# A change to a kernel

A Trainium2 kernel in raw Bass. Each change is traced through the code before it is run; then its result is given, and at the end why.

## The inputs

From the reference program:

~~~python
kernel_name = 'mk_prb_d1_jaxref_r4_551a56'
~~~

The reference program's inputs, by name, type and shape:

~~~text
L0_attn_x: float32 [8, 1024, 512]
L0_attn_Wq: float32 [256, 512]
L0_attn_Wk: float32 [256, 512]
L0_attn_Wv: float32 [512, 512]
L0_attn_Wog: float32 [512, 512]
L0_attn_Wig: float32 [8, 512]
L0_attn_big: float32 [8]
L0_attn_Wfg: float32 [8, 512]
L0_attn_bfg: float32 [8]
L0_attn_gamma: float32 [8, 64]
L0_attn_Wout: float32 [512, 512]
L0_ffn_w_gate: float32 [2048, 512]
L0_ffn_w_up: float32 [2048, 512]
L0_ffn_w_down: float32 [512, 2048]
~~~

## The kernel

This version passes the check below. Parts that the changes do not touch are left out, as marked.

~~~python
from contextlib import ExitStack
import concourse.bass as bass
from concourse import mybir
ALU = mybir.AluOpType
ACT = mybir.ActivationFunctionType
AX = mybir.AxisListType
F32 = mybir.dt.float32
F32R = mybir.dt.float32r
F16 = mybir.dt.float16
BF16 = mybir.dt.bfloat16
I32 = mybir.dt.int32
P = 128
D = 512
KC = D // P
BATCH, SEQ = 8, 1024
BLOCK = 256
NCH = BLOCK // P
NB = BATCH * SEQ // BLOCK
PER_SEQ = SEQ // BLOCK
NH, DQ, DV = 8, 32, 64
NG = 2
HG = NH // NG
assert HG == KC
VW = DV + 2
GW = HG * VW
HID = 2048
NJ = HID // P
GR = 40
G_LOW = 64
NU = 2 * NH * DQ
XS = 2.0 ** 8
WS = 2.0 ** 14
HS = 2.0 ** -50
OS = 2.0 ** 10
QKS = 2.0 ** 5
CAP = 15.0
LN_EPS, EPS = 1e-5, 1e-6
USES = (["gates", "q", "k", "v0", "v1", "ffn0", "ffn1", "ffn2", "ffn3", "wT", "ffn4", "wbc", "kT", "ffn5", "o0",
         "ffn6", "st0", "ffn7", "ffn8", "st1", "ffn9", "ffn10", "st2", "ffn11", "hoT0", "ffn12", "st3", "o1",
         "ffn13", "att0", "ffn14", "ffn15", "hoT1", "xT0", "xT1", "att1"])
NUSE = len(USES)
assert NUSE % 3 == 0
def bank_no(name):
    return USES.index(name) % 3
def uses_of(b, before=NUSE):
    return len(USES[b:before:3])
AFTER = {j: [] for j in range(NJ)}
# ... lines 48 to 54 left out
AFTER[8] = ["es2", "pv1", "center0"]
AFTER[9] = ["scale0", "xn1"]
AFTER[10] = ["heads0", "es3", "pv2"]
AFTER[11] = ["hoT0"]
AFTER[12] = ["pv3", "o1", "center1"]
AFTER[13] = ["att0", "scale1"]
AFTER[14] = ["heads1"]
AFTER[15] = ["hoT1", "xT0", "xT1"]
UNIT_IN = {j + 1: int(step[-1]) for j in AFTER for step in AFTER[j] if step.startswith("pv")}
SLOT = 2048
GCOLS = KC * GR
SLOTS = {"qk": 0, "v": 1, "o": 2, "out": 3, "g": 4, "u": 8, "d": 12}
PARTS = {"gates": 1, "qk": 1, "v": 1, "o": 1, "out": 1, "g": 4, "u": 4, "d": 4}
WNAMES = list(PARTS)
NS = len(WNAMES)
NSLOT = 16
GROUPS = [["gates", "qk", "v"], ["g"], ["u"], ["d"], ["o"], ["out"]]
POOL_LOW = [("qk", 0), ("v", 0), ("g", 0), ("g", 2), ("u", 0)]
PE_LOW = [("g", 1), ("g", 3), ("u", 1)]
def pieces(names):
    return [(n, k) for n in names for k in range(PARTS[n])]
ORDER = pieces(n for names in GROUPS for n in names)
NPIECES = len(ORDER)
def low_done(piece):
    before = ORDER[:ORDER.index(piece) + 1]
    for own in (POOL_LOW, PE_LOW):
        if piece in own:
            return len([p_ for p_ in before if p_ in own])
    return len([p_ for p_ in before if p_ not in POOL_LOW and p_ not in PE_LOW])
START = 1
DVE_OWN = 58
class Count:
    def __init__(self, sem, per):
        self.sem, self.per, self.k = sem, per, 0
    def step(self, ins):
        self.k += 1
        ins.then_inc(self.sem, 1)
    def settle(self, eng, i):
        eng.wait_ge(self.sem, i * self.per + self.k)
    def close(self):
        assert self.k == self.per, (self.k, self.per)
def mlstm_mlp_kernel(nc, x, w_dram, gate_bias, gamma, out):
    ctx = ExitStack()
    with ctx:
        def sb(name, shape, dt):
            return ctx.enter_context(nc.sbuf_tensor(name, shape, dt))
        def pb(name):
            return ctx.enter_context(nc.psum_tensor(name, [P, 512], F32))
        def sem(name):
            return ctx.enter_context(nc.semaphore(name))
        slots = sb("weights", [P, NSLOT, 2, SLOT], F16)
        w_gates = sb("parts_gates", [P, KC, P], F16)
        def in_slot(name):
            return slots[:, SLOTS[name], :, :]
# ... lines 109 to 112 left out
        w_g = slots[:, SLOTS["g"]:SLOTS["g"] + KC, :, :]
        w_u = slots[:, SLOTS["u"]:SLOTS["u"] + KC, :, :]
        w_d = slots[:, SLOTS["d"]:SLOTS["d"] + 4, :, :].rearrange("p s h (j f) -> p s h j f", j=4)
        ident = sb("ident", [P, P], F32)
        spread = sb("spread", [P, NG, P], F32R)
        diag = sb("diag", [P, NH], F32)
        own_head = sb("own_head", [P, GW], F32)
        restart = sb("restart", [NH, BLOCK], F32)
        keep = sb("keep", [P, NB + 1], F32)
        ones = sb("ones", [NH, P], F32)
        amax = sb("amax", [P, NPIECES], F32)
        amax_own = sb("amax_own", [P, NS], F32)
        amax_row = sb("amax_row", [NH, NS], F32)
        amax_diag = sb("amax_diag", [NH, NS], F32)
        amax_all = sb("amax_all", [P, NS], F32)
        amax_out = sb("amax_out", [P, KC], F32)
        out_scale = sb("out_scale", [P, KC], F32)
        minus_one = sb("minus_one", [P, P], F16)
        scale_diag = {n: sb(f"scale_{n}", [P, P], F32) for n in ("g", "u")}
        pow2 = sb("pow2", [P, NS], F32)
        wscale = sb("wscale", [P, NS], F32)
        unscale = sb("unscale", [P, NS + 4], F32)
        bias = sb("bias", [GR, 1], F32)
        gam = sb("gam", [P, KC], F32)
        half_pow = sb("half_pow", [P, NH], F32)
        begun = sb("begun", [1, 16], F32)
        ln_eps = sb("ln_eps", [P, NCH], F32)
        xs = sb("xs", [P, NCH], F32)
        minus_xs = sb("minus_xs", [P, NCH], F32)
        sc = {n: i for i, n in enumerate(WNAMES)}
        xt = sb("xt", [P, KC, 2, BLOCK], F16)
        we_r = sb("we_r", [GR, BLOCK], F32R)
        pair_r = sb("pair_r", [P, NH, P], F16)
        pair_l = sb("pair_l", [P, BLOCK], F16)
        sizes = [("qs", 512), ("qi", 512), ("kf", 512), ("kt", 512),
                 ("v", NCH * NH * VW), ("to", 512), ("pm", 1024), ("lf", 256), ("ip", 256), ("bc", 256),
                 ("mm", 256), ("upd", GW), ("num", NH * VW),
# ... lines 150 to 161 left out
        def in_arena(n):
            return arena[:, n * SLOT:(n + 1) * SLOT]
        def as_f32(n):
            return slots[:, n, :, :].rearrange("p h n -> p (h n)").bitcast(F32)
# ... lines 166 to 197 left out
        HB = 3
# ... lines 199 to 216 left out
        w_max_all = sem("w_max_all")
        w_diag = sem("w_diag")
        w_low_full = sem("w_low_full")
        w_split_act = sem("w_split_act")
# ... lines 221 to 228 left out
        pool_set = sem("pool_set")
        ready_set = sem("ready_set")
        first_xt = sem("first_xt")
        x_loaded = sem("x_loaded")
# ... lines 233 to 258 left out
        num_ready = sem("num_ready")
        state_ready = sem("state_ready")
        centered = sem("centered")
        squared = sem("squared")
# ... lines 263 to 274 left out
        def high(name, k):
            return w_gates[:, :, 0:GR] if name == "gates" else slots[:, SLOTS[name] + k, 0, :]
        def low(name, k):
            return w_gates[:, :, G_LOW:G_LOW + GR] if name == "gates" else slots[:, SLOTS[name] + k, 1, :]
        def staged(name, k):
            w = stage[name, k]
            return w.rearrange("p (k f) -> p k f", k=KC) if name == "gates" else w
        def wait_split(eng, name, k):
            n = low_done((name, k))
            if (name, k) in POOL_LOW:
                eng.wait_ge(w_split_pool, n)
            elif (name, k) in PE_LOW:
                eng.wait_ge(w_split_act, n)
            else:
                eng.wait_ge(w_split, n)
        low_banks = (*work, o_bank)
        def bank(name):
            return work[bank_no(name)]
        def free_of(name):
            return work_free[bank_no(name)]
        def wait_bank(eng, i, name):
            n, b = USES.index(name), bank_no(name)
            eng.wait_ge(work_free[b], START + i * uses_of(b) + uses_of(b, n))
        def wait_full(eng, i, name):
            eng.wait_ge(work_full, i * NUSE + USES.index(name) + 1)
        def wait_drained(eng, i, name):
            b = bank_no(name)
            eng.wait_ge(work_free[b], START + i * uses_of(b) + uses_of(b, USES.index(name)) + 1)
        block = ctx.enter_context(nc.Block())
        x_blocks = x.rearrange("(i c p) d -> i p c d", c=NCH, p=P)
        out_blocks = out.rearrange("(i c p) d -> i p c d", c=NCH, p=P)
        @block.sync
        def _(sp):
# ... lines 308 to 310 left out
            for n, k in ORDER:
                if (n, k) == ("d", 3):
                    wait_split(sp, "qk", 0)
                if n == "out":
                    wait_split(sp, "v", 0)
                step = GCOLS if n == "gates" else SLOT
                sp.dma_start(stage[n, k], w_dram[n][:, k * step:(k + 1) * step]).then_inc(w_loaded[n, k], 16)
            with sp.Fori(0, NB) as i:
                sp.wait_ge(res_copied, NCH * (i + 1))
                sp.dma_start(xin, x_blocks[bass.ds((i + 1) % NB, 1), :, :, :]).then_inc(x_loaded, 16)
                sp.wait_ge(res_done, START + NCH * (i + 1))
                sp.dma_start(out_blocks[bass.ds(i, 1), :, :, :], res).then_inc(out_stored, 16)
            sp.wait_ge(x_loaded, 16 * (NB + 1))
            sp.wait_ge(out_stored, START + 16 * NB)
        @block.gpsimd
        def _(pool):
            g = nc.gpsimd
            own_k = [0]
            def link(ins):
                own_k[0] += 1
                ins.then_inc(pool_set, 1)
                pool.wait_ge(pool_set, own_k[0])
            def norm_factors(i, own):
                own.step(g.tensor_tensor(rstd, mean_var[:, :, 1], ln_eps[:, :], ALU.add))
                own.settle(pool, i)
                own.step(g.tensor_tensor(rstd, rstd, half_pow[:, 0:NCH], ALU.pow))
                own.settle(pool, i)
                own.step(g.tensor_tensor(shift, rstd, minus_xs[:, :], ALU.mult))
                own.settle(pool, i)
                own.step(g.tensor_tensor(rstd, rstd, xs[:, :], ALU.mult))
                g.tensor_tensor(shift, shift, mean_var[:, :, 0], ALU.mult).then_inc(factors_ready, 1)
            link(g.memset(ident[:, :], 0.0))
            link(g.affine_select(out=ident[:, :], in_=ident[:, :], compare_op=ALU.not_equal, fill=1.0, base=0,
                                 pattern=[[-1, P]], channel_multiplier=1))
            link(g.memset(ones[:, :], 1.0))
# ... lines 346 to 368 left out
            def pool_low(n, k):
                pool.wait_ge(w_hi, ORDER.index((n, k)) + 1)
                g.tensor_tensor(low(n, k), staged(n, k), high(n, k), ALU.subtract).then_inc(w_split_pool, 1)
# ... lines 372 to 394 left out
            for n, started in enumerate((*work_free, out_stored, res_done, exp_done, p_ready, num_ready, ho_ready,
                                         state_ready)):
                g.memset(begun[0:1, n:n + 1], 0.0).then_inc(started, START)
            wait_split(pool, "out", 0)
            link(g.memset(v[:, :, :, DV:DV + 1], 1.0))
            g.memset(v[:, :, :, DV + 1:VW], 0.0).then_inc(ready_set, 1)
            pool.wait_ge(ready_set, 1)
            with pool.Fori(0, NB) as i:
                own = Count(pool_own, 8)
                def pair(c):
                    g.tensor_tensor(pair_r[0:GR, :, :],
                                    uhl[0:GR, c * P:(c + 1) * P].unsqueeze(1).broadcast_to((GR, NH, P)),
                                    diag[0:GR, :].unsqueeze(2).broadcast_to((GR, NH, P)),
                                    ALU.mult).then_inc(pair_ready, 1)
                pool.wait_ge(parts_ready, i + 1)
                pair(0)
                for j in range(NJ):
# ... lines 412 to 414 left out
                    for step in AFTER[j]:
                        if step.startswith("es"):
                            k = int(step[-1])
                            pool.wait_ge(exp_done, START + i * 4 + k + 1)
                            own.step(g.tensor_tensor(begun[0:1, 15:16], half_pow[0:1, 0:1], half_pow[0:1, 1:2],
                                                     ALU.add))
# ... lines 421 to 434 left out
        def _(act):
            s = nc.scalar
            def high_part(n, k):
                if n == "u":
                    wait_split(act, "g", k)
                elif n == "d":
                    wait_split(act, "u", k)
                elif n == "out":
                    wait_split(act, "o", 0)
                w, scale = staged(n, k), wscale[:, sc[n]:sc[n] + 1]
                if (n, k) in POOL_LOW:
                    s.activation(w, w, ACT.Copy, scale=scale).then_inc(w_in_place, 1)
                    act.wait_ge(w_in_place, low_done((n, k)))
                    s.activation(high(n, k), w, ACT.Copy).then_inc(w_hi, 1)
                elif n == "out":
                    for c in range(KC):
                        part = slice(c * D, (c + 1) * D)
                        s.activation(high(n, k)[:, part], w[:, part], ACT.Copy,
                                     scale=out_scale[:, c:c + 1]).then_inc(w_hi, 1)
                else:
                    s.activation(high(n, k), w, ACT.Copy, scale=scale).then_inc(w_hi, 1)
            def low_from_pe(n, k):
                act.wait_ge(w_low_full, low_done((n, k)))
                for c in range(KC):
                    ins = s.activation(low(n, k)[:, c * D:(c + 1) * D], low_banks[c][:, :], ACT.Copy)
                ins.then_inc(w_split_act, 1)
            def x_high(i, c, src):
                s.activation(xt[:, :, 0, c * P:(c + 1) * P], src.rearrange("p (k t) -> p k t", k=KC),
                             ACT.Copy).then_inc(xt_hi, 1)
            def norm_x(i, c):
                act.wait_ge(factors_ready, i + 1)
                s.activation(xn[:, c, :], xin[:, c, :], ACT.Identity, bias=shift[:, c:c + 1],
                             scale=rstd[:, c:c + 1]).then_inc(xn_ready, 1)
            for c in range(NCH):
                norm_x(0, c)
                act.wait_ge(first_xt, c + 1)
                x_high(0, c, (e_bank, s_bank)[c][:, :])
            for r, names in enumerate(GROUPS):
                act.wait_ge(w_scaled, r + 2 if names == ["out"] else r + 1)
                for n, k in pieces(names):
                    high_part(n, k)
                    if (n, k) == ("g", 2):
                        low_from_pe("g", 1)
                    elif (n, k) == ("u", 0):
                        low_from_pe("g", 3)
                    elif (n, k) == ("u", 2):
                        low_from_pe("u", 1)
            act.wait_ge(w_unscaled, 1)
            act.wait_ge(ready_set, 1)
            with act.Fori(0, NB) as i:
                own = Count(act_own, 2)
                wait_full(act, i, "gates")
                s.activation(lf[0:GR, :], bank("gates")[G_LOW:G_LOW + GR, 0:BLOCK], ACT.Copy).then_inc(gates_low, 1)
                wait_drained(act, i, "gates")
                own.step(s.activation(tg[0:GR, :], lf[0:GR, :], ACT.Tanh, bias=bias[:, 0:1],
                                      scale=unscale[0:GR, 0:1]))
                own.settle(act, i)
                own.step(s.activation(lf[0:NH, :], tg[32:32 + NH, :], ACT.Exp, scale=-CAP))
                own.settle(act, i)
                s.activation(lf[0:NH, :], lf[0:NH, :], ACT.Ln, bias=1.0).then_inc(log_f_ready, 1)
                wait_full(act, i, "q")
                s.activation(at["qs"], bank("q")[:, :], ACT.Copy,
                             scale=unscale[:, NS:NS + 1]).then_inc(free_of("q"), 1)
                wait_full(act, i, "k")
                s.activation(at["kf"], bank("k")[:, :], ACT.Copy,
                             scale=unscale[:, sc["qk"]:sc["qk"] + 1]).then_inc(free_of("k"), 1)
                wait_drained(act, i, "k")
                s.activation(qp[:, 0, :, :], qs, ACT.Copy, scale=unscale[:, NS + 2:NS + 3]).then_inc(qk_hi, 1)
                s.activation(kp[:, 0, :, :], kf, ACT.Copy, scale=unscale[:, NS + 2:NS + 3]).then_inc(qk_hi, 1)
                for c in range(NCH):
                    wait_full(act, i, f"v{c}")
                    s.activation(v[:, c, :, 0:DV], bank(f"v{c}")[:, :].rearrange("p (h e) -> p h e", h=NH), ACT.Copy,
                                 scale=unscale[:, sc["v"]:sc["v"] + 1]).then_inc(free_of(f"v{c}"), 1)
                act.wait_ge(out_stored, START + 16 * i)
                act.wait_ge(x_loaded, 16 * (i + 1))
                for c in range(NCH):
                    s.activation(res[:, c, :], xin[:, c, :], ACT.Copy).then_inc(res_copied, 1)
                for j in range(NJ):
# ... lines 513 to 515 left out
                    s.activation(tt[:, j % 2, :], bank(f"ffn{j}")[:, 0:BLOCK], ACT.Tanh,
                                 scale=unscale[:, sc["g"]:sc["g"] + 1]).then_inc(tanh_done, 1)
                    wait_drained(act, i, f"ffn{j}")
                    s.activation(hh[:, j % HB, 0, :], tt[:, j % 2, :], ACT.Copy).then_inc(h_hi, 1)
# ... lines 520 to 522 left out
                    for step in AFTER[j]:
                        k = int(step[-1]) if step[-1].isdigit() else 0
                        if step == "wT":
                            wait_full(act, i, "wT")
# ... lines 527 to 532 left out
                        elif step in ("o0", "o1"):
                            wait_full(act, i, step)
                            act.wait_ge(ho_ready, START + i * NCH + k)
                            s.activation(to, bank(step)[:, :], ACT.Tanh,
                                         scale=unscale[:, sc["o"]:sc["o"] + 1]).then_inc(free_of(step), 1)
                        elif step.startswith("pv"):
                            act.wait_ge(pv_full, i * 4 + k + 1)
                            act.wait_ge(ho_ready, START + i * NCH + k // 2)
                            s.activation(num[:, HG * (k % 2):HG * (k % 2) + HG, :],
                                         o_bank[:, 0:GW].rearrange("p (h e) -> p h e", h=HG),
# ... lines 543 to 557 left out
        def _(dve):
            d = nc.vector
            k = [0]
            def link(ins):
                k[0] += 1
                ins.then_inc(dve_set, 1)
                dve.wait_ge(dve_set, k[0])
            def maximum(n, k):
                dve.wait_ge(w_loaded[n, k], 16)
                c = ORDER.index((n, k))
                if n == "out":
                    link(d.tensor_reduce(amax_out[:, :], stage[n, k].rearrange("p (k f) -> p k f", k=KC), AX.X,
                                         ALU.max, apply_absolute_value=True))
                    link(d.tensor_tensor(amax_out[:, :], amax_out[:, :], gam[:, :], ALU.mult))
                    link(d.tensor_reduce(amax[:, c:c + 1], amax_out[:, :], AX.X, ALU.max, apply_absolute_value=True))
                    return
                link(d.tensor_reduce(amax[:, c:c + 1], stage[n, k], AX.X, ALU.max, apply_absolute_value=True))
            def own_maximum(r):
                names = GROUPS[r]
                c, a = ORDER.index((names[0], 0)), sc[names[0]]
                if PARTS[names[0]] > 1:
                    ins = d.tensor_reduce(amax_own[:, a:a + 1], amax[:, c:c + PARTS[names[0]]], AX.X, ALU.max)
                else:
                    ins = d.tensor_copy(amax_own[:, a:a + len(names)], amax[:, c:c + len(names)])
                ins.then_inc(w_max, 1)
            def row_maximum(r):
                n = len(GROUPS[r])
                dve.wait_ge(w_turned, r + 1)
                row = d.tensor_reduce(amax_row[0:n, r:r + 1], acc[0][0:n, r % 4 * P:r % 4 * P + P], AX.X, ALU.max)
                if n == 1:
                    row.then_inc(w_max_row, 1)
                else:
                    link(row)
                    d.tensor_scalar(amax_diag[0:n, 0:n], ident[0:n, 0:n], amax_row[0:n, r:r + 1], None,
                                    ALU.mult).then_inc(w_max_row, 1)
            def scales(r):
                n = len(GROUPS[r])
                a = sc[GROUPS[r][0]]
                b = a + n
                dve.wait_ge(w_max_all, r + 1)
                link(d.tensor_scalar(amax_all[:, a:b], acc[1][:, 8 * r:8 * r + n], 1e-30, None, ALU.max))
                link(d.tensor_scalar(pow2[:, a:b].bitcast(I32), amax_all[:, a:b].bitcast(I32), 0x7F800000, None,
                                     ALU.bitwise_and))
                link(d.reciprocal(wscale[:, a:b], pow2[:, a:b]))
                d.tensor_scalar(wscale[:, a:b], wscale[:, a:b], WS, None, ALU.mult).then_inc(w_scaled, 1)
                dve.wait_ge(w_scaled, r + 1)
            def low_part(n, k):
                dve.wait_ge(w_hi, ORDER.index((n, k)) + 1)
                if n == "out":
                    for c in range(KC):
                        part = slice(c * D, (c + 1) * D)
                        dve.wait_ge(w_hi, ORDER.index((n, k)) + 1 + c)
                        ins = d.scalar_tensor_tensor(out=low(n, k)[:, part], in0=staged(n, k)[:, part],
                                                     scalar=out_scale[:, c:c + 1], in1=high(n, k)[:, part],
                                                     op0=ALU.mult, op1=ALU.subtract)
                    ins.then_inc(w_split, 1)
                    return
                d.scalar_tensor_tensor(out=low(n, k), in0=staged(n, k), scalar=wscale[:, sc[n]:sc[n] + 1],
                                       in1=high(n, k), op0=ALU.mult, op1=ALU.subtract).then_inc(w_split, 1)
            def scale_on_diagonal(n):
                d.tensor_scalar(scale_diag[n][:, :], ident[:, :], wscale[:, sc[n]:sc[n] + 1], None,
                                ALU.mult).then_inc(w_diag, 1)
            def stats(step):
                for c in range(NCH):
                    step(d.bn_stats(bn6[:, c, :], xin[:, c, :]))
            def means():
                for c in range(NCH):
                    d.bn_aggr(mean_var[:, c, :], bn6[:, c, :]).then_inc(stats_ready, 1)
            def x_low(i, c, src, done):
                dve.wait_ge(xt_hi, NCH * i + c + 1)
                d.tensor_tensor(xt[:, :, 1, c * P:(c + 1) * P], src.rearrange("p (k t) -> p k t", k=KC),
                                xt[:, :, 0, c * P:(c + 1) * P], ALU.subtract).then_inc(done, 1)
            back = 1.0 / (XS * WS)
            def factor(name, f):
                link(d.tensor_scalar(unscale[:, sc[name]:sc[name] + 1], pow2[:, sc[name]:sc[name] + 1], f, None,
                                     ALU.mult))
            dve.wait_ge(x_loaded, 16)
            stats(link)
            means()
            dve.wait_ge(consts, 1)
            maximum("gates", 0)
            maximum("qk", 0)
            maximum("v", 0)
            own_maximum(0)
            maximum("g", 0)
            row_maximum(0)
            for c in range(NCH):
                x_low(0, c, (e_bank, s_bank)[c][:, :], xt_ready)
            scales(0)
            maximum("g", 1)
            low_part("gates", 0)
            maximum("g", 2)
            maximum("g", 3)
            own_maximum(1)
            for name, f in (("gates", back / CAP), ("qk", back), ("v", back)):
                factor(name, f)
            row_maximum(1)
            link(d.tensor_scalar(unscale[:, NS:NS + 1], unscale[:, sc["qk"]:sc["qk"] + 1], float(DQ) ** -0.5, None,
                                 ALU.mult))
            link(d.tensor_scalar(unscale[:, NS + 2:NS + 3], wscale[:, sc["qk"]:sc["qk"] + 1], QKS / WS, None,
                                 ALU.mult))
            scales(1)
            link(d.tensor_scalar(minus_one[:, :], ident[:, :], -1.0, None, ALU.mult))
            scale_on_diagonal("g")
            maximum("u", 0)
            maximum("u", 1)
            maximum("u", 2)
            maximum("u", 3)
            own_maximum(2)
            link(d.tensor_scalar(unscale[:, NS + 3:NS + 4], pow2[:, sc["qk"]:sc["qk"] + 1], 1.0 / QKS, None,
                                 ALU.mult))
            link(d.tensor_tensor(unscale[:, NS + 3:NS + 4], unscale[:, NS + 3:NS + 4], unscale[:, NS + 3:NS + 4],
                                 ALU.mult))
            row_maximum(2)
            dve.wait_ge(small_loaded, 32)
            link(d.tensor_scalar(bias[:, :], bias[:, :], 1.0 / CAP, None, ALU.mult))
            factor("g", back / 2)
            scales(2)
            scale_on_diagonal("u")
            maximum("d", 0)
            maximum("d", 1)
            maximum("d", 2)
            maximum("d", 3)
            own_maximum(3)
            link(d.tensor_tensor(unscale[:, NS + 1:NS + 2], pow2[:, sc["g"]:sc["g"] + 1],
                                 pow2[:, sc["u"]:sc["u"] + 1], ALU.mult))
            row_maximum(3)
            maximum("o", 0)
            own_maximum(4)
            scales(3)
            row_maximum(4)
            link(d.tensor_tensor(unscale[:, NS + 1:NS + 2], unscale[:, NS + 1:NS + 2],
                                 pow2[:, sc["d"]:sc["d"] + 1], ALU.mult))
            link(d.tensor_scalar(unscale[:, NS + 1:NS + 2], unscale[:, NS + 1:NS + 2], 2.0 ** 5 / WS, None,
                                 ALU.mult))
            maximum("out", 0)
            own_maximum(5)
            scales(4)
            factor("o", back / 2)
            row_maximum(5)
            low_part("u", 2)
            scales(5)
            d.tensor_scalar(out_scale[:, :], gam[:, :], wscale[:, sc["out"]:sc["out"] + 1], None,
                            ALU.mult).then_inc(w_scaled, 1)
            dve.wait_ge(w_scaled, len(GROUPS) + 1)
            d.tensor_scalar(unscale[:, sc["out"]:sc["out"] + 1], pow2[:, sc["out"]:sc["out"] + 1],
                            1.0 / (WS * OS * 2), None, ALU.mult).then_inc(w_unscaled, 1)
            low_part("u", 3)
            for n in range(4):
                low_part("d", n)
            low_part("o", 0)
            low_part("out", 0)
            dve.wait_ge(w_unscaled, 1)
            dve.wait_ge(ready_set, 1)
            def add_mlstm(i, c):
                wait_full(dve, i, f"att{c}")
                dve.wait_ge(res_copied, i * NCH + c + 1)
                d.scalar_tensor_tensor(out=res[:, c, :], in0=bank(f"att{c}")[:, :],
                                       scalar=unscale[:, sc["out"]:sc["out"] + 1], in1=res[:, c, :],
                                       op0=ALU.mult, op1=ALU.add).then_inc(free_of(f"att{c}"), 1)
            with dve.Fori(0, NB) as i:
                own = Count(dve_own, DVE_OWN)
                def stack(h):
                    rows = slice(h * DQ, (h + 1) * DQ)
                    for n, (q_part, k_part) in enumerate(((0, 0), (1, 0), (0, 1))):
                        to_ = slice((h + n) % HG * DQ, ((h + n) % HG + 1) * DQ)
                        d.tensor_copy(qq[to_, :, h, :], qp[rows, q_part, :, :]).then_inc(stacks_ready, 1)
                        d.tensor_copy(kk[to_, :, h, :], kp[rows, k_part, :, :]).then_inc(stacks_ready, 1)
                dve.wait_ge(gates_low, i + 1)
                d.tensor_tensor(lf[0:GR, :], bank("gates")[0:GR, 0:BLOCK], lf[0:GR, :],
                                ALU.add).then_inc(free_of("gates"), 1)
                dve.wait_ge(log_f_ready, i + 1)
                own.step(d.tensor_scalar(lf[0:NH, :], lf[0:NH, :], -1.0, None, ALU.mult))
                own.step(d.tensor_scalar(ip[0:NH, :], tg[0:NH, :], CAP, None, ALU.mult))
                own.settle(dve, i)
                own.step(d.tensor_tensor_scan(bc[0:NH, :], restart[:, :], lf[0:NH, :], 0.0, ALU.mult, ALU.add))
# ... lines 734 to 739 left out
                for c in range(NCH):
                    span, end = slice(c * P, (c + 1) * P), c * P + P - 1
                    prev = m_carry if c == 0 else mm[0:NH, c * P - 1:c * P]
                    own.step(d.tensor_scalar(wr[0:NH, span], uu[0:NH, span], prev, -1.0, ALU.subtract, ALU.mult))
                    own.step(d.tensor_scalar(wr[32:32 + NH, span], aa[0:NH, span], uu[0:NH, end:end + 1], None,
                                             ALU.subtract))
                d.tensor_scalar(wr[64:64 + NH, :], mm[0:NH, :], -1.0, None, ALU.mult).then_inc(rows_ready, 1)
                own.step(d.tensor_copy(uhl[0:NH, :], uu[0:NH, :]))
                own.step(d.tensor_copy(a_hi[0:NH, :], aa[0:NH, :]))
                own.step(d.tensor_copy(pair_l[64:64 + NH, :], aa[0:NH, :]))
                own.settle(dve, i)
                own.step(d.tensor_scalar(m_carry, mm[0:NH, BLOCK - 1:BLOCK], keep[0:NH, bass.ds(i + 1, 1)], None,
                                         ALU.mult))
                own.step(d.tensor_tensor(uhl[32:32 + NH, :], uu[0:NH, :], uhl[0:NH, :], ALU.subtract))
                d.tensor_tensor(pair_l[96:96 + NH, :], aa[0:NH, :], a_hi[0:NH, :],
                                ALU.subtract).then_inc(parts_ready, 1)
                dve.wait_ge(qk_hi, 2 * (i + 1))
                own.step(d.scalar_tensor_tensor(out=qp[:, 1, :, :], in0=qs, scalar=unscale[:, NS + 2:NS + 3],
                                                in1=qp[:, 0, :, :], op0=ALU.mult, op1=ALU.subtract))
                own.step(d.scalar_tensor_tensor(out=kp[:, 1, :, :], in0=kf, scalar=unscale[:, NS + 2:NS + 3],
                                                in1=kp[:, 0, :, :], op0=ALU.mult, op1=ALU.subtract))
                own.settle(dve, i)
                for j in range(NJ):
# ... lines 763 to 770 left out
                    for step in AFTER[j]:
                        k_ = int(step[-1]) if step[-1].isdigit() else 0
                        if step.startswith("stack"):
                            stack(k_)
# ... lines 775 to 798 left out
                        elif step.startswith("es"):
                            dve.wait_ge(s_full, i * 4 + k_ + 1)
                            dve.wait_ge(masked, i * 4 + k_ + 1)
                            d.scalar_tensor_tensor(out=pm[:, k_ % 2, :], in0=s_bank[:, :],
                                                   scalar=unscale[:, NS + 3:NS + 4], in1=pm[:, k_ % 2, :],
                                                   op0=ALU.mult, op1=ALU.mult).then_inc(p_ready, 1)
                        elif step.startswith("pv"):
# ... lines 806 to 811 left out
                            d.scalar_tensor_tensor(out=state[:, g, :], in0=state[:, g, :],
                                                   scalar=decay[:, g, c:c + 1], in1=upd, op0=ALU.mult,
                                                   op1=ALU.add).then_inc(state_ready, 1)
                            if k_ == 3:
                                dve.wait_ge(state_ready, START + i * 5 + 4)
                                d.tensor_scalar(at["state"], at["state"], keep[:, bass.ds(i + 1, 1)], None,
                                                ALU.mult).then_inc(state_ready, 1)
                        elif step.startswith("center"):
                            dve.wait_ge(num_ready, START + i * 4 + 2 * k_ + 2)
                            own.step(d.tensor_reduce(hsum, num[:, :, 0:DV], AX.X, ALU.add))
                            own.settle(dve, i)
                            own.step(d.tensor_scalar(mu, hsum, 1.0 / DV, None, ALU.mult))
                            own.settle(dve, i)
                            d.tensor_tensor(num[:, :, 0:DV], num[:, :, 0:DV],
# ... lines 826 to 831 left out
                            own.settle(dve, i)
                            own.step(d.tensor_scalar(den, den, EPS, None, ALU.add))
                            own.settle(dve, i)
                            own.step(d.reciprocal(rden, den))
# ... lines 836 to 866 left out
                for c in range(NCH):
# ... lines 868 to 870 left out
                    wait_drained(dve, i, f"att{c}")
                    d.scalar_tensor_tensor(out=res[:, c, :], in0=acc[c][:, :], scalar=unscale[:, NS + 1:NS + 2],
                                           in1=res[:, c, :], op0=ALU.mult, op1=ALU.add).then_inc(res_done, 1)
                own.close()
        @block.tensor
        def _(pe):
            t = nc.tensor
            def three(dst, w, a, first, last):
                t.matmul(dst, w[0], a[0], start=first, stop=False, skip_group_check=True)
                t.matmul(dst, w[0], a[1], start=False, stop=False, skip_group_check=True)
                return t.matmul(dst, w[1], a[0], start=False, stop=last, skip_group_check=True)
            def by_feature(dst, w, f0, f1):
                for k in range(KC):
                    mm_ = three(dst, (w[:, 0, k, f0:f1], w[:, 1, k, f0:f1]), (xt[:, k, 0, :], xt[:, k, 1, :]),
                                k == 0, k == KC - 1)
                return mm_
            def by_token(dst, c, w):
                span = slice(c * P, (c + 1) * P)
                for k in range(KC):
                    mm_ = three(dst, (xt[:, k, 0, span], xt[:, k, 1, span]), (w[:, 0, k, :], w[:, 1, k, :]),
                                k == 0, k == KC - 1)
                return mm_
            pe.wait_ge(consts, 1)
            for c in range(NCH):
                pe.wait_ge(xn_ready, c + 1)
                for k in range(KC):
                    tr = t.transpose((e_bank, s_bank)[c][:, k * P:(k + 1) * P], xn[:, c, k * P:(k + 1) * P],
                                     ident[:, :])
                tr.then_inc(first_xt, 1)
            def low_by_pe(n, k):
                i_ = low_done((n, k))
                pe.wait_ge(w_diag, 1 if n == "g" else 2)
                pe.wait_ge(w_hi, ORDER.index((n, k)) + 1)
                if i_ > 1:
                    pe.wait_ge(w_split_act, i_ - 1)
                for c in range(KC):
                    part = slice(c * D, (c + 1) * D)
                    t.matmul(low_banks[c][:, :], scale_diag[n][:, :], staged(n, k)[:, part], start=True, stop=False)
                    mm_ = t.matmul(low_banks[c][:, :], minus_one[:, :], high(n, k)[:, part], start=False, stop=True)
                mm_.then_inc(w_low_full, 1)
            for r, names in enumerate(GROUPS):
                n, a = len(names), sc[names[0]]
                pe.wait_ge(w_max, r + 1)
                t.transpose(acc[0][0:n, r % 4 * P:r % 4 * P + P], amax_own[:, a:a + n],
                            ident[:, :]).then_inc(w_turned, 1)
                pe.wait_ge(w_max_row, r + 1)
                row = amax_row[0:n, r:r + 1] if n == 1 else amax_diag[0:n, 0:n]
                t.matmul(acc[1][:, 8 * r:8 * r + n], ones[0:n, :], row, start=True, stop=True).then_inc(w_max_all, 1)
                if names == ["g"]:
                    low_by_pe("g", 1)
                elif names == ["u"]:
                    low_by_pe("g", 3)
                elif names == ["o"]:
                    low_by_pe("u", 1)
            pe.wait_ge(w_split_act, len(PE_LOW))
            pe.wait_ge(xt_ready, NCH)
            with pe.Fori(0, NB) as i:
                def down(j):
                    pe.wait_ge(h_ready, i * NJ + j + 1)
                    for c in range(NCH):
                        if j == 0:
                            pe.wait_ge(res_done, START + i * NCH)
                        span = slice(c * P, (c + 1) * P)
                        h = hh[:, j % HB, :, :]
                        mm_ = three(acc[c][:, :], (h[:, 0, span], h[:, 1, span]), (w_d[:, j // 4, 0, j % 4, :], w_d[:, j // 4, 1, j % 4, :]),
                                    j == 0, j == NJ - 1)
                        if j == NJ - 1:
                            mm_.then_inc(acc_full, 1)
                def project(c):
                    wait_drained(pe, i, f"hoT{c}")
                    for n in range(KC):
                        mm_ = three(bank(f"att{c}")[:, :], (ho[:, 0, n, :], ho[:, 1, n, :]),
                                    (w_out[:, 0, n, :], w_out[:, 1, n, :]), n == 0, n == KC - 1)
                    mm_.then_inc(work_full, 1)
                wait_bank(pe, i, "gates")
                pe.wait_ge(work_free[bank_no("xT1")], START + i * uses_of(bank_no("xT1")))
                for k in range(KC):
                    for half in range(2):
# ... lines 949 to 959 left out
                for j in range(NJ):
                    name = f"ffn{j}"
                    wait_bank(pe, i, name)
                    if j in UNIT_IN:
                        pe.wait_ge(p_ready, START + i * 4 + UNIT_IN[j] + 1)
                    for k in range(KC):
                        if j in UNIT_IN:
# ... lines 967 to 977 left out
                    for step in AFTER[j]:
                        k = int(step[-1]) if step[-1].isdigit() else 0
                        if step in USES:
                            wait_bank(pe, i, step)
                        if step == "wT":
                            pe.wait_ge(we_ready, i + 1)
                            for c in range(NCH):
                                tr = t.transpose(bank(step)[:, c * 72:(c + 1) * 72], we[0:72, c * P:(c + 1) * P],
                                                 ident[0:72, 0:72])
                            tr.then_inc(work_full, 1)
                        elif step == "wbc":
# ... lines 989 to 993 left out
                        elif step == "kT":
                            wait_drained(pe, i, "k")
                            for c in range(NCH):
                                for g in range(NG):
                                    n = c * NG + g
                                    tr = t.transpose(bank(step)[:, n * P:(n + 1) * P], kf[:, g, c * P:(c + 1) * P],
                                                     ident[:, :])
                            tr.then_inc(work_full, 1)
                        elif step.startswith("es"):
                            c, g = k // 2, k % 2
                            span = slice(c * P, (c + 1) * P)
                            pe.wait_ge(pair_ready, i * NCH + c + 1)
                            pe.wait_ge(exp_done, START + i * 4 + k)
                            t.matmul(e_bank[:, :], pair_l[:, span], pair_r[:, g * HG:(g + 1) * HG, :], start=True,
                                     stop=True).then_inc(e_full, 1)
                            pe.wait_ge(stacks_ready, (i + 1) * 6 * HG)
                            pe.wait_ge(p_ready, START + i * 4 + k)
                            for h in range(HG):
                                mm_ = t.matmul(s_bank[:, h * P:(h + 1) * P], kk[:, g, h, span], qq[:, g, h, span],
                                               start=True, stop=True)
                            mm_.then_inc(s_full, 1)
                        elif step in ("o0", "o1"):
                            by_token(bank(step)[:, :], k, w_o).then_inc(work_full, 1)
                        elif step.startswith("pv"):
                            c, g = k // 2, k % 2
                            span = slice(c * P, (c + 1) * P)
                            pe.wait_ge(qi_ready, i + 1)
                            pe.wait_ge(state_ready, START + i * 5 + (k - 1 if c else 0))
                            pe.wait_ge(num_ready, START + i * 4 + k)
                            t.matmul(o_bank[:, 0:GW], qi[:, g, span], state[:, g, :], start=True, stop=False,
                                     skip_group_check=True)
                            wait_drained(pe, i, f"v{c}")
                            wait_bank(pe, i, f"st{k}")
                            wait_drained(pe, i, "kT")
                            t.matmul(bank(f"st{k}")[:, 0:GW], kt[:, c, g * P:(g + 1) * P],
                                     v[:, c, g * HG:(g + 1) * HG, :], start=True,
                                     stop=True).then_inc(work_full, 1)
                        elif step.startswith("xT"):
                            pe.wait_ge(xn_ready, NCH * (i + 1) + k + 1)
                            for n in range(KC):
                                tr = t.transpose(bank(step)[:, n * P:(n + 1) * P], xn[:, k, n * P:(n + 1) * P],
                                                 ident[:, :])
                            tr.then_inc(work_full, 1)
                        elif step.startswith("hoT"):
                            pe.wait_ge(ho_ready, START + i * NCH + k + 1)
                            for n in range(KC):
                                tr = t.transpose(bank(step)[:, n * P:(n + 1) * P], hof[:, n * P:(n + 1) * P],
                                                 ident[:, :])
                            tr.then_inc(work_full, 1)
                        elif step == "att0":
# ... lines 1044 to 1048 left out
def kernel(L0_attn_x, L0_attn_Wq, L0_attn_Wk, L0_attn_Wv, L0_attn_Wog, L0_attn_Wig, L0_attn_big, L0_attn_Wfg,
# ... lines 1050 to 1053 left out
    def tiles(w):
        a = np.asarray(w).T
        return np.ascontiguousarray(a.reshape(-1, P, a.shape[1]).transpose(1, 0, 2)).reshape(P, -1)
# ... lines 1057 to 1070 left out
    ap = {n: nc.dram_tensor(f"{n}_dram", a.shape, F32, kind="ExternalInput").ap() for n, a in arrays.items()}
    out = nc.dram_tensor("out_dram", (BATCH * SEQ, D), F32, kind="ExternalOutput").ap()
# ... lines 1073 to 1076 left out
~~~

## The check

Each version is built for the chip and then run in the instruction-level simulator with its race detector on. The run must end, and the outputs must be finite and agree with the reference within bounds. A version can fail by a data race, a semaphore race, a deadlock, NaN or inf, wrong values, a read of memory that it has not written, or a refusal by the build. The simulator fills memory that was never written with NaN and refuses most reads of bytes that still belong to an earlier tile.

## Change 1, to the kernel above

~~~diff
--- before.py
+++ after.py
@@ -70,7 +70,7 @@
 NSLOT = 16
 GROUPS = [["gates", "qk", "v"], ["g"], ["u"], ["d"], ["o"], ["out"]]
 POOL_LOW = [("qk", 0), ("v", 0), ("g", 0), ("g", 2), ("u", 0)]
-PE_LOW = [("g", 1), ("g", 3), ("u", 1)]
+PE_LOW = [("g", 1), ("g", 3)]
 def pieces(names):
     return [(n, k) for n in names for k in range(PARTS[n])]
 ORDER = pieces(n for names in GROUPS for n in names)
@@ -128,7 +128,7 @@
         amax_out = sb("amax_out", [P, KC], F32)
         out_scale = sb("out_scale", [P, KC], F32)
         minus_one = sb("minus_one", [P, P], F16)
-        scale_diag = {n: sb(f"scale_{n}", [P, P], F32) for n in ("g", "u")}
+        scale_diag = {"g": sb("scale_g", [P, P], F32)}
         pow2 = sb("pow2", [P, NS], F32)
         wscale = sb("wscale", [P, NS], F32)
         unscale = sb("unscale", [P, NS + 4], F32)
@@ -473,14 +473,13 @@
                 act.wait_ge(w_scaled, r + 2 if names == ["out"] else r + 1)
                 for n, k in pieces(names):
                     high_part(n, k)
-                    if (n, k) == ("g", 2):
+                    if (n, k) == ("g", 3):
                         low_from_pe("g", 1)
-                    elif (n, k) == ("u", 0):
+                    elif (n, k) == ("u", 2):
                         low_from_pe("g", 3)
-                    elif (n, k) == ("u", 2):
-                        low_from_pe("u", 1)
             act.wait_ge(w_unscaled, 1)
-            act.wait_ge(ready_set, 1)
+            act.wait_ge(state_ready, START)
+            wait_split(act, "out", 0)
             with act.Fori(0, NB) as i:
                 own = Count(act_own, 2)
                 wait_full(act, i, "gates")
@@ -636,6 +635,7 @@
             means()
             dve.wait_ge(consts, 1)
             maximum("gates", 0)
+            link(d.tensor_scalar(minus_one[:, :], ident[:, :], -1.0, None, ALU.mult))
             maximum("qk", 0)
             maximum("v", 0)
             own_maximum(0)
@@ -657,7 +657,6 @@
             link(d.tensor_scalar(unscale[:, NS + 2:NS + 3], wscale[:, sc["qk"]:sc["qk"] + 1], QKS / WS, None,
                                  ALU.mult))
             scales(1)
-            link(d.tensor_scalar(minus_one[:, :], ident[:, :], -1.0, None, ALU.mult))
             scale_on_diagonal("g")
             maximum("u", 0)
             maximum("u", 1)
@@ -666,28 +665,27 @@
             own_maximum(2)
             link(d.tensor_scalar(unscale[:, NS + 3:NS + 4], pow2[:, sc["qk"]:sc["qk"] + 1], 1.0 / QKS, None,
                                  ALU.mult))
-            link(d.tensor_tensor(unscale[:, NS + 3:NS + 4], unscale[:, NS + 3:NS + 4], unscale[:, NS + 3:NS + 4],
-                                 ALU.mult))
+            link(d.tensor_scalar(unscale[:, NS + 3:NS + 4], unscale[:, NS + 3:NS + 4], unscale[:, NS + 3:NS + 4],
+                                 None, ALU.mult))
             row_maximum(2)
             dve.wait_ge(small_loaded, 32)
             link(d.tensor_scalar(bias[:, :], bias[:, :], 1.0 / CAP, None, ALU.mult))
             factor("g", back / 2)
             scales(2)
-            scale_on_diagonal("u")
             maximum("d", 0)
             maximum("d", 1)
             maximum("d", 2)
             maximum("d", 3)
             own_maximum(3)
-            link(d.tensor_tensor(unscale[:, NS + 1:NS + 2], pow2[:, sc["g"]:sc["g"] + 1],
-                                 pow2[:, sc["u"]:sc["u"] + 1], ALU.mult))
+            link(d.tensor_scalar(unscale[:, NS + 1:NS + 2], pow2[:, sc["g"]:sc["g"] + 1],
+                                 pow2[:, sc["u"]:sc["u"] + 1], None, ALU.mult))
             row_maximum(3)
             maximum("o", 0)
             own_maximum(4)
             scales(3)
             row_maximum(4)
-            link(d.tensor_tensor(unscale[:, NS + 1:NS + 2], unscale[:, NS + 1:NS + 2],
-                                 pow2[:, sc["d"]:sc["d"] + 1], ALU.mult))
+            link(d.tensor_scalar(unscale[:, NS + 1:NS + 2], unscale[:, NS + 1:NS + 2],
+                                 pow2[:, sc["d"]:sc["d"] + 1], None, ALU.mult))
             link(d.tensor_scalar(unscale[:, NS + 1:NS + 2], unscale[:, NS + 1:NS + 2], 2.0 ** 5 / WS, None,
                                  ALU.mult))
             maximum("out", 0)
@@ -695,6 +693,7 @@
             scales(4)
             factor("o", back / 2)
             row_maximum(5)
+            low_part("u", 1)
             low_part("u", 2)
             scales(5)
             d.tensor_scalar(out_scale[:, :], gam[:, :], wscale[:, sc["out"]:sc["out"] + 1], None,
@@ -708,7 +707,8 @@
             low_part("o", 0)
             low_part("out", 0)
             dve.wait_ge(w_unscaled, 1)
-            dve.wait_ge(ready_set, 1)
+            dve.wait_ge(state_ready, START)
+            wait_split(dve, "out", 0)
             def add_mlstm(i, c):
                 wait_full(dve, i, f"att{c}")
                 dve.wait_ge(res_copied, i * NCH + c + 1)
@@ -899,7 +899,7 @@
                 tr.then_inc(first_xt, 1)
             def low_by_pe(n, k):
                 i_ = low_done((n, k))
-                pe.wait_ge(w_diag, 1 if n == "g" else 2)
+                pe.wait_ge(w_diag, 1)
                 pe.wait_ge(w_hi, ORDER.index((n, k)) + 1)
                 if i_ > 1:
                     pe.wait_ge(w_split_act, i_ - 1)
@@ -920,8 +920,6 @@
                     low_by_pe("g", 1)
                 elif names == ["u"]:
                     low_by_pe("g", 3)
-                elif names == ["o"]:
-                    low_by_pe("u", 1)
             pe.wait_ge(w_split_act, len(PE_LOW))
             pe.wait_ge(xt_ready, NCH)
             with pe.Fori(0, NB) as i:
@@ -1017,6 +1015,7 @@
                         elif step.startswith("pv"):
                             c, g = k // 2, k % 2
                             span = slice(c * P, (c + 1) * P)
+                            pe.wait_ge(ready_set, 1)
                             pe.wait_ge(qi_ready, i + 1)
                             pe.wait_ge(state_ready, START + i * 5 + (k - 1 if c else 0))
                             pe.wait_ge(num_ready, START + i * 4 + k)
~~~

### Trace

1. The diff, in order.
 - `PE_LOW` loses `("u", 1)`, so `low_done` and `wait_split` route it to `w_split`.
 - `scale_diag` keeps only `"g"`, and one [P, P] fp32 buffer goes.
 - ACT prologue: `low_from_pe("g", 1)` moves from after g2 to after g3. `low_from_pe("g", 3)` moves from after u0 to after u2. The u1 call goes.
 - ACT and DVE: `ready_set` is replaced by `state_ready >= START` plus `wait_split(.., "out", 0)`.
 - DVE: `minus_one` is built earlier. `scale_on_diagonal("u")` goes. Three `tensor_tensor` products on `unscale` become `tensor_scalar` with a [P, 1] scalar. `low_part("u", 1)` is added.
 - PE: `w_diag` wait is 1, the u1 call goes, and each `pv` step gains `pe.wait_ge(ready_set, 1)`.

2. Counts after the `PE_LOW` edit. There are 17 pieces: 5 Pool, 2 PE, 10 DVE. The DVE members in `ORDER` are gates 1, u1 2, u2 3, u3 4, d0 to d3 5 to 8, o 9, out 10. DVE issues `low_part` as gates, u1, u2, u3, d0..d3, o, out. Every increment therefore matches its index. g1 is 1 and g3 is 2 on `w_split_act`, and PE waits for `len(PE_LOW)` = 2. The counts agree.

3. Can the moved ACT calls block ACT on itself? `high_part` for u waits `wait_split(act, "g", k)`, where g1 and g3 are ACT's own increments. ACT order is now g0, g1, g2, g3, low g1, u0, u1, u2, low g3, u3. u1 needs `w_split_act` 1, issued before u0. u3 needs 2, issued just before u3. Neither wait precedes its increment.

4. Can PE and ACT wait on each other? PE does low g1 in group "g", after the group's matmul. It needs `w_diag` 1 and `w_hi` at g1. DVE gives `w_diag` after `scales(1)`, which needs only that matmul. Low g3 is in group "u"; it needs `w_hi` at g3 and `w_split_act` 1. ACT raises `w_hi` for g3 before low g1, then waits only for `w_low_full` 1, which PE's g1 work has given. ACT later waits for `w_low_full` 2 after u2, and PE's g3 work needs nothing later than low g1. There is no cycle, and the four `low_banks` are still reused only after ACT's evacuation.

5. Does u1 on DVE create a cycle? ACT `high_part("d", 1)` waits `w_split` 2. DVE reaches `low_part("u", 1)` after `row_maximum(5)`. That needs PE through group "out", where PE no longer stops in group "o". Past the low parts of step 4, PE needs `w_max` 6 and earlier rows, all DVE and load work. The load of out waits for the Pool split of v, and d3 for that of qk, which need ACT's first group. ACT stalled at d1 holds none of these: u1 high is issued earlier, so `w_hi` satisfies DVE. d2 and d3 then wait 3 and 4 for u2 and u3; u3 comes after `scales(5)`, whose PE parts are independent of d. This closes.

6. Operands of `low_part("u", 1)`: `staged`, `wscale` for u and `high`, the form already used for u2. `wscale` for u was finished at `scales(2)`, with `dve.wait_ge(w_scaled, r + 1)`. The written half slot 9 might have held g1's staging (the `stage` definition is left out). Even so, ACT's u1 high waits for g1's split first, and DVE waits for that high through `w_hi`. The staged u1 bytes are kept until d1's wait on `w_split` 2.

7. `minus_one` sits after `dve.wait_ge(consts, 1)` and `maximum("gates", 0)`. It reads `ident`, which PE also reads after `consts`. It is linked, so it has completed before the later `w_diag` increment that PE waits on. `scale_diag["u"]` has no printed reader left, and `w_diag` receives one increment, matching the wait of 1.

8. The three `tensor_scalar` forms. The scalar is a [P, 1] fp32 SBUF column, the form the Trainium skill allows VectorE to read per partition. The first squares column NS+3 in place; the element, scalar and output are the same location. The preceding `link` waited for its value. `pow2` for g, u and d come from `scales(1)`, `scales(2)` and `scales(3)`, each linked before use. `scales(3)` precedes the multiplication by d. Values are the same products. The read-after-write warning for scalar operands on VectorE is met by the `dve_set` wait in `link`.

9. What did `ready_set` order for ACT and DVE? Pool raised it after the initial increments, after `wait_split(pool, "out", 0)`, and after the two `v` memsets. Now `state_ready` is the last of the `begun` loop, so its increment follows the constants set earlier on Pool and the other START increments. `wait_split(.., "out", 0)` is count 10, so DVE is finished with every staging buffer it reads. DVE's `low_part("out", 0)` had waited for ACT's `w_hi` increments, so the same count also covers ACT's own copies and the PE lows. DVE's first loop act waits for `gates_low`, hence ACT. Pool's own subtractions lie in partly left-out lines; no printed Pool line between the `begun` loop and the `v` memsets does one. Each Q7 core takes Pool instructions in order and completion needs all eight, as the Trainium skill's GPSIMD page describes, so a later increment covers earlier work.

10. Could `state_ready >= 1` be met by a different increment? DVE adds to it only in `pv`, after the `st0` matmul. That matmul needs `wait_drained(pe, i, "v0")`, which ACT gives inside its loop after its own wait. DVE passes its own wait first. The Pool increment is the only one that can meet either.

11. PE weights at i = 0. `w_split_act` 2 no longer covers u1. ffn0 is use 5, bank 2; the earlier use of that bank is `"k"`, use 2. `wait_bank` wants START + 1, freed by ACT's copy of k, after ACT's wait of 10 on `w_split`. u1 low is increment 2, so it is covered. The Pool splits come through ACT's `state_ready` wait. The gates, q, k, v section is left out, but its pieces have not changed engine.

12. The riskiest place: ACT may write `v[:, c, :, 0:DV]` while Pool still sets columns 64 and 65. ACT covers elements 0 to 63 of each 66, Pool 64 and 65, so no element is shared. Pool's memsets still wait for all staging splits. Who reads columns 64 and 65? The `st{k}` matmul in `pv` reads all of `v`, now behind `pe.wait_ge(ready_set, 1)`. The pm-by-v unit belongs to `UNIT_IN[j]`, with key one past the `pv` step, so it follows that wait on PE (its body is left out). `ready_set` rises after the second memset, and the first was linked before it.

13. Can PE hang on `ready_set` in the loop? Pool needs only `w_split` 10, a prologue count of DVE that depends on no PE loop work. For i = 0, 16 and 31 the wait is still 1 and nothing clears it in printed lines. On later trips ACT rewrites only 0 to 63, so the constants stay.

14. Remaining START waiters: PE on `work_free`, `exp_done`, `p_ready`, `num_ready`, `state_ready` and `res_done`; ACT on `out_stored` and `ho_ready`. Each later producer sits behind one of these waits, as SP's `out_stored` sits behind `res_done` and ACT's copies.

15. Weighing: no count, cycle or unordered shared byte is found. The riskiest access is the matmul read of `v` columns 64 and 65, closed by `pe.wait_ge(ready_set, 1)`. The residual risk is the left-out lines and interleaved `v` writes. The forecast is that the version passes.

Verdict before the run: it passes the check (chance of passing: 84 in 100).

### Result

The version passed the check. It also gave the right result on a Trainium2 chip.

## Why change 1 passed

A near version deadlocked:

~~~text
DeadlockException: Deadlock detected!
simulate(): machine quiescent with 19 timeline(s) still parked — deadlock:
  core 0 I-1453: parked on SemWait { wait: SyncWait { sync_type: semaphore, id: 124, ant_name: Some("w_split_act"), wait_mode: sem_ge_imm, wait_value: Some(3), wait_reg: None }, receive_overhead_ns: 12 }
  core 0 I-225: parked on SemWait { wait: SyncWait { sync_type: semaphore, id: 128, ant_name: Some("w_split"), wait_mode: sem_ge_imm, wait_value: Some(9), wait_reg: None }, receive_overhead_ns: 35 }
[cut]
~~~

From that version to this one:

~~~diff
--- before.py
+++ after.py
@@ -71,5 +71,5 @@
 GROUPS = [["gates", "qk", "v"], ["g"], ["u"], ["d"], ["o"], ["out"]]
 POOL_LOW = [("qk", 0), ("v", 0), ("g", 0), ("g", 2), ("u", 0)]
-PE_LOW = [("g", 1), ("g", 3), ("u", 1)]
+PE_LOW = [("g", 1), ("g", 3)]
 def pieces(names):
     return [(n, k) for n in names for k in range(PARTS[n])]
@@ -129,5 +129,5 @@
         out_scale = sb("out_scale", [P, KC], F32)
         minus_one = sb("minus_one", [P, P], F16)
-        scale_diag = {n: sb(f"scale_{n}", [P, P], F32) for n in ("g", "u")}
+        scale_diag = {"g": sb("scale_g", [P, P], F32)}
         pow2 = sb("pow2", [P, NS], F32)
         wscale = sb("wscale", [P, NS], F32)
@@ -478,6 +478,4 @@
                     elif (n, k) == ("u", 2):
                         low_from_pe("g", 3)
-                    elif (n, k) == ("d", 3):
-                        low_from_pe("u", 1)
             act.wait_ge(w_unscaled, 1)
             act.wait_ge(state_ready, START)
@@ -675,5 +673,4 @@
             factor("g", back / 2)
             scales(2)
-            scale_on_diagonal("u")
             maximum("d", 0)
             maximum("d", 1)
@@ -697,4 +694,5 @@
             factor("o", back / 2)
             row_maximum(5)
+            low_part("u", 1)
             low_part("u", 2)
             scales(5)
@@ -902,5 +900,5 @@
             def low_by_pe(n, k):
                 i_ = low_done((n, k))
-                pe.wait_ge(w_diag, 1 if n == "g" else 2)
+                pe.wait_ge(w_diag, 1)
                 pe.wait_ge(w_hi, ORDER.index((n, k)) + 1)
                 if i_ > 1:
@@ -923,6 +921,4 @@
                 elif names == ["u"]:
                     low_by_pe("g", 3)
-                elif names == ["out"]:
-                    low_by_pe("u", 1)
             pe.wait_ge(w_split_act, len(PE_LOW))
             pe.wait_ge(xt_ready, NCH)
~~~

The place that could most easily have broken is ACT's `high_part("d", 1)`, which runs `wait_split(act, "u", k)` first. The rule, from the code, is that an engine must not wait on an increment that it issues only later in its own stream.

In the near version `("u", 1)` is in `PE_LOW`, so that wait is `w_split_act` 3. The third increment comes from ACT's own `low_from_pe("u", 1)`, placed after `("d", 3)`. ACT stops at d1 and never reaches it.

The message fits: one instruction is parked on `w_split_act` 3. It names no engine: ACT's wait at d1 and PE's `pe.wait_ge(w_split_act, len(PE_LOW))` both want 3. Another is parked on `w_split` 9, which is `out` in that version (9 DVE pieces); that is likely Pool in `wait_split(pool, "out", 0)`, starved downstream.

Here u1 belongs to DVE, so d1 waits for `w_split` 2. `low_part("u", 1)` gives it before `scales(5)` and needs only `w_hi` 9, which ACT raised at u1, before any d piece. The same move leaves `w_split_act` with two increments, both issued by ACT before u3, which matches PE's wait of 2.

The trace in hindsight. Step 5 decided it: it follows ACT into d1 and shows that DVE's u1 needs nothing from a stalled ACT. Steps 2 and 3 supply the counts (5 Pool, 2 PE, 10 DVE; u1 is 2 on `w_split`).



Step 6 guessed the staging layout, since `stage` is left out. Steps 9, 10, 12 and 14 rested partly on left-out Pool, DVE and PE lines. The pass settles, for this build and these inputs in the simulator, the doubts about `ready_set` and the interleaved `v` writes; the chip run gave the right result too. Step 15 ranked the `v` read as riskiest, while the near version broke at the d1 wait that step 5 closes.

To carry over. When a staged piece of work moves to another engine or later in its stream, find each wait on its completion and check that no engine waits for an increment that it issues itself only afterwards.
